# A change to a kernel

A Trainium2 kernel in raw Bass. Each change is traced through the code before it is run; then its result is given, and at the end why.

## The inputs

From the reference program:

~~~python
kernel_name = 'mk_conv_preact_d2_conv_nchw64_704276'
_drawn_inputs = setup_inputs
def setup_inputs(seed: int = 0):
    np.random.seed(seed)
    _w = jnp.asarray
    def _rec_inputs():
        import jax
        import jax.numpy as jnp
        _gk = jax.random.key(seed)
        x = -7.109e-05 + 0.9999 * jax.random.normal(jax.random.fold_in(_gk, 1), (16, 64, 256, 256), jnp.float32)
        return x
    x = _rec_inputs()
    def _L0_conv_setup():
        import jax, jax.numpy as jnp
        import numpy as np
        B, C, H, W, K = (16, 64, 256, 256, 7)
        PAD = K // 2
        HID = C // 4
        key = jax.random.key(seed)
        k_x, k_w1, k_w2 = jax.random.split(key, 3)
        x = jax.random.normal(k_x, (B, C, H, W), dtype=jnp.float32)
        w1 = jax.random.normal(k_w1, (C, HID), dtype=jnp.float32) * (1.0 / np.sqrt(C))
        b1 = jnp.zeros((HID,), dtype=jnp.float32)
        w2 = jax.random.normal(k_w2, (HID, C * K * K), dtype=jnp.float32) * (1.0 / np.sqrt(HID))
        b2 = jnp.zeros((C * K * K,), dtype=jnp.float32)
        return {'x': x, 'w1': w1, 'b1': b1, 'w2': w2, 'b2': b2}
    _L0_conv_all = _L0_conv_setup()
    _L0_conv_in = {k: v for k, v in _L0_conv_all.items() if k in ('w1', 'b1', 'w2', 'b2', )}
    del _L0_conv_all
    def _L1_conv_setup():
        import jax, jax.numpy as jnp
        import numpy as np
        BLOCK = 8
        BIT = 8
        def _dct_mat(n=BLOCK):
            i = np.arange(n)
            k = np.arange(n)[:, None]
            D = np.cos(np.pi * (2 * i + 1) * k / (2 * n))
            s = np.full((n, 1), np.sqrt(2.0 / n))
            s[0, 0] = np.sqrt(1.0 / n)
            return jnp.asarray((D * s).astype(np.float32))
        key = jax.random.key(seed)
        k1, _ = jax.random.split(key)
        N, C, H, W = (16, 64, 256, 256)
        x = jax.random.normal(k1, (N, C, H, W), dtype=jnp.float32)
        q_table = jnp.ones((8, 8), dtype=jnp.float32)
        return {'x': x, 'q_table': q_table, 'is_encoder': 1}
    _L1_conv_all = _L1_conv_setup()
    _L1_conv_in = {k: v for k, v in _L1_conv_all.items() if k in ('q_table', )}
    del _L1_conv_all
    return {
        "x": x,
        "L0_conv_w1": _L0_conv_in["w1"],
        "L0_conv_b1": _L0_conv_in["b1"],
        "L0_conv_w2": _L0_conv_in["w2"],
        "L0_conv_b2": _L0_conv_in["b2"],
        "L1_conv_q_table": _L1_conv_in["q_table"],
    }
def setup_inputs(seed=0):
    import zlib
    import numpy as np
    out = dict(_drawn_inputs(seed))
    spreads = {'L0_conv_b1': (0.0, 0.1), 'L0_conv_b2': (0.0, 0.1), 'L1_conv_q_table': (1.0, 0.2)}
    factors = {'L0_conv_w1': 33.651}
    for name, (base, spread) in spreads.items():
        noise = np.random.default_rng([zlib.crc32(name.encode()), seed]).standard_normal(out[name].shape)
        drawn = base * np.exp(spread * noise) if base else spread * noise
        out[name] = jnp.asarray(drawn.astype(out[name].dtype))
    for name, factor in factors.items():
        out[name] = (out[name] * factor).astype(out[name].dtype)
    return out
~~~

## The kernel

This version passes the check below. Parts that the changes do not touch are left out, as marked.

~~~python
from contextlib import ExitStack
import numpy as np
import concourse.bass as bass
from concourse import mybir
F32 = mybir.dt.float32
I8 = mybir.dt.int8
I32 = mybir.dt.int32
ALU = mybir.AluOpType
ACT = mybir.ActivationFunctionType
B, C, H, W = 16, 64, 256, 256
TAPS, PAD, HID = 7, 3, 16
NQ = TAPS * TAPS
EPS = 1e-5
P = 128
NCH = B * C
PAIRS = NCH // 2
BLK = 32
NBLK = H // BLK
PB = 2 * NBLK
SH = 3
HALO0 = SH * BLK
KP = HALO0 + SH * 2 * PAD
STEPS = -(-TAPS // SH)
WP = W + 2 * PAD
SLOTS = BLK + 2 * PAD
JOBS = C // 2
JS = 4
SLICES = -(-STEPS * SLOTS // JS)
NSLOT = SLICES * JS
HW = H * W
NH = 2
IMG = NH * W
DEEP = 4
GROUPS = PAIRS // DEEP
BG = JOBS // DEEP
MLP_STEPS = 8
LEAD = 2 * JOBS + MLP_STEPS
def constants():
    sel = np.zeros((NSLOT, NQ, KP), np.float32)
    def partition(shift, row):
        if row < 0:
            return HALO0 + 2 * PAD * shift + row + PAD
        if row >= BLK:
            return HALO0 + 2 * PAD * shift + PAD + row - BLK
        return BLK * shift + row
    for t in range(STEPS):
        for slot in range(SLOTS):
            edge = "top" if slot < PAD else "bottom" if slot >= PAD + BLK else ""
            m = slot if edge == "top" else slot - 2 * PAD if edge else slot - PAD
            for dy in range(TAPS):
                row = m + dy - PAD
                if edge == "top" and row < 0:
                    row = -row
                if edge == "bottom" and row >= BLK:
                    row = 2 * (BLK - 1) - row
                for s in range(SH):
                    dx = SH * t + s
                    if dx < TAPS:
                        sel[t * SLOTS + slot, dy * TAPS + dx, partition(s, row)] += 1
    sel = sel.reshape(SLICES, JS, NQ, KP).transpose(0, 2, 1, 3).reshape(SLICES, NQ, JS * KP)
    i, k = np.arange(8), np.arange(8)[:, None]
    d = np.cos(np.pi * (2 * i + 1) * k / 16) * np.where(k == 0, np.sqrt(1 / 8), np.sqrt(2 / 8))
    dct = np.kron(np.eye(P // 8), d.astype(np.float32).T).astype(np.float32)
    cols = np.zeros((P, 4 + HID), np.float32)
    cols[:, 0] = np.where(np.arange(P) % 8 == 0, -8.0, 0.0)
    cols[NQ // 2, 1] = 1.0
    cols[:HID, 4:] = np.eye(HID)
    return {"c_sel": np.ascontiguousarray(sel), "c_dct": dct, "c_cols": cols}
def build(nc, x, w1, b1, w2, b2, q_table, c_sel, c_dct, c_cols, out):
    x_rows = x.rearrange("b c h w -> (b c h) w")
    out_rows = out.rearrange("b c h w -> (b c h) w")
    PR = 2 * H
    with ExitStack() as ctx:
        def sb(name, shape, dt=F32):
            return ctx.enter_context(nc.sbuf_tensor(name, shape, dt))
        def psum(name, shape):
            return ctx.enter_context(nc.psum_tensor(name, shape, F32))
        def sem(name):
            return ctx.enter_context(nc.semaphore(name))
        xb = [sb(f"xb{i}", [P, PB * WP]) for i in range(DEEP)]
        xb3 = [t[:, :].rearrange("p (j w) -> p j w", w=WP) for t in xb]
        bt = sb("bt", [P, 2 * C * NSLOT])
        bands = bt[:, :].rearrange("p (c s) -> p c s", s=NSLOT)
        stage = [sb(f"stage{i}", [P, 2, STEPS, 3, BLK]) for i in range(2)]
        sel = [sb(f"sel{i}", [NQ, JS * KP]) for i in range(2)]
        wjob = [sb(f"wjob{i}", [NQ, C]) for i in range(2)]
        v = [sb(f"v{i}", [P, 2, IMG]) for i in range(DEEP)]
        y = [sb(f"y{i}", [P, 2, IMG]) for i in range(2)]
        xq = [sb(f"xq{i}", [P, 2, IMG], I8) for i in range(2)]
        o = [sb(f"o{i}", [P, 2, IMG]) for i in range(2)]
        invq = sb("invq", [P, IMG])
        q8 = sb("q8", [P, 8])
        dct = sb("dct", [P, P])
        cols = sb("cols", [P, 4 + HID])
        kern = sb("kern", [NQ, 2 * C])
        c0 = sb("c0", [P, 4 * C])
        ones = sb("ones", [P, P])
        avg = sb("avg", [P, P])
        neg1 = sb("neg1", [NQ, P])
        xs = [sb(f"xs{i}", [P, 2 * IMG]) for i in range(DEEP)]
        st = sb("st", [P, C, 6])
# ... lines 102 to 110 left out
        logits, sig, kmean = (sb(n, [NQ, C]) for n in ("logits", "sig", "kmean"))
# ... lines 112 to 125 left out
        ps_band = psum("ps_band", [P, IMG])
        ps_small = psum("ps_small", [P, IMG])
        consts_in = sem("consts_in")
        params_in = sem("params_in")
        consts_set = sem("consts_set")
# ... lines 131 to 133 left out
        w2q_ready = sem("w2q_ready")
# ... lines 135 to 140 left out
        deviations_ready = sem("deviations_ready")
        deviations_product = sem("deviations_product")
        var_chain = sem("var_chain")
# ... lines 144 to 151 left out
        kernel_chain = sem("kernel_chain")
# ... lines 153 to 156 left out
        kernels_ready = sem("kernels_ready")
        pair_in = [sem(f"pair_in{i}") for i in range(DEEP)]
        sel_in = [sem(f"sel_in{i}") for i in range(2)]
        wjob_ready = sem("wjob_ready")
# ... lines 161 to 179 left out
        gmom_product = sem("gmom_product")
        gmom_read = sem("gmom_read")
# ... lines 182 to 187 left out
        rstd1_done = sem("rstd1_done")
        def pair_n(i):
            return i + DEEP + 1
        def chan_n(i, ch):
            return 2 * (i + DEEP) + ch + 1
        def job_n(k):
            return k + 3
        block = ctx.enter_context(nc.Block())
        @block.sync
        def _(sp):
            sp.dma_start(dct[:, :], c_dct).then_inc(consts_in, 16)
            sp.dma_start(cols[:, :], c_cols).then_inc(consts_in, 16)
            for g in range(P // 8):
                sp.dma_start(q8[8 * g:8 * g + 8, :], q_table).then_inc(consts_in, 16)
            sp.dma_start(w2s, w2).then_inc(params_in, 16)
            sp.dma_start(w1b[:, :, :], w1.rearrange("(o c) h -> o c h", o=1).broadcast_to([NQ, C, HID]))\
              .then_inc(params_in, 16)
            sp.dma_start(b1b[:, :], b1.rearrange("(o h) -> o h", o=1).broadcast_to([NQ, HID])).then_inc(params_in, 16)
            with nc.allow_non_contiguous_dma(reason="a table of 3136 numbers, once"):
                sp.dma_start(b2s[:, :], b2.rearrange("(c q) -> q c", q=NQ)).then_inc(params_in, 16)
            def load_stat(j, buf):
                sp.wait_ge(stat_read, pair_n(j - DEEP))
                sp.dma_start(xs[buf][:, :].rearrange("p (u w) -> p u w", w=W),
                             x_rows[bass.ds(j * PR, PR), :].rearrange("(u p) w -> p u w", p=P))\
                  .then_inc(stat_in[buf], 16)
            def load_sel(k, par):
                sp.wait_ge(band_product, job_n(k - 2))
                sp.dma_start(sel[par][:, :], c_sel[bass.ds(k % JOBS % SLICES, 1), :, :].rearrange("o q n -> (o q) n"))\
                  .then_inc(sel_in[par], 16)
            def load_pair(i, buf):
                sp.wait_ge(conv_done, chan_n(i - DEEP, 1))
                to = slice(PAD, PAD + W)
                src = x_rows[bass.ds(i * PR, PR), :].rearrange("(j r) w -> r j w", r=BLK)
                sp.dma_start(xb3[buf][0:BLK, :, to], src).then_inc(pair_in[buf], 16)
                src = x_rows[bass.ds(i * PR + BLK - PAD, PR - BLK), :].rearrange("(j r) w -> r j w", r=BLK)
                sp.dma_start(xb3[buf][HALO0:HALO0 + PAD, 1:PB, to], src[0:PAD, :, :]).then_inc(pair_in[buf], 16)
                src = x_rows[bass.ds(i * PR + BLK, PR - BLK), :].rearrange("(j r) w -> r j w", r=BLK)
                sp.dma_start(xb3[buf][HALO0 + PAD:HALO0 + 2 * PAD, 0:PB - 1, to], src[0:PAD, :, :])\
                  .then_inc(pair_in[buf], 16)
            def shift_pair(i, buf):
                sp.wait_ge(padded, i + 1)
                for s in range(1, SH):
                    for rows, first in ((BLK, 0), (2 * PAD, HALO0)):
                        sp.dma_start(xb[buf][first + rows * s:first + rows * (s + 1), 0:PB * WP - s],
                                     xb[buf][first:first + rows, s:PB * WP]).then_inc(shifted[buf], 16)
            def store_pair(i, par):
                sp.wait_ge(o_ready, pair_n(i))
                sp.dma_start(out_rows[bass.ds(i * PR, PR), :].rearrange("(u p) w -> p u w", p=P),
                             o[par][:, :, :].rearrange("p c (u w) -> p (c u) w", w=W)).then_inc(out_sent[par], 16)
            def step(i, buf, stat=True, behind=True, pair=True, slices=True):
                if stat:
                    load_stat(i + LEAD + DEEP - 1, (buf - 1) % DEEP)
                shift_pair(i + 1, (buf + 1) % DEEP)
                if behind:
                    store_pair(i - 2, buf % 2)
                if pair:
                    load_pair(i + DEEP, buf)
                if slices:
                    load_sel(i + 2 + JOBS, buf % 2)
            with sp.Fori(0, LEAD // DEEP) as n:
                for k in range(DEEP):
                    load_stat(DEEP * n + k, k)
            for k in range(DEEP - 1):
                load_stat(LEAD + k, k)
            sp.wait_ge(xb_zeroed, DEEP)
            for k in range(DEEP):
                load_pair(k, k)
            for k in range(2):
                load_sel(JOBS + k, k)
            shift_pair(0, 0)
            stat_end, sel_end = PAIRS - LEAD - DEEP + 1, PAIRS - JOBS - 2
            for k in range(DEEP):
                step(k, k, behind=(k >= 2))
            with sp.Fori(1, stat_end // DEEP) as n:
                for k in range(DEEP):
                    step(DEEP * n + k, k)
# ... lines 264 to 279 left out
            for par in range(2):
                sp.wait_ge(out_sent[par], 16 * (PAIRS // 2 + 1))
        @block.gpsimd
        def _(pool):
            nc.gpsimd.memset(ones[:, :], 1.0).then_inc(consts_set, 1)
            nc.gpsimd.memset(avg[:, :], 1.0 / P).then_inc(consts_set, 1)
            nc.gpsimd.memset(neg1[:, :], -1.0).then_inc(consts_set, 1)
            pool.sem_inc(wjob_ready, 2)
            pool.sem_inc(staged, DEEP)
            pool.sem_inc(out_sent[0], 16)
            pool.sem_inc(out_sent[1], 16)
            for t in xb:
                nc.gpsimd.memset(t[:, :], 0.0).then_inc(xb_zeroed, 1)
            def copy_kernels(k, par):
                pool.wait_ge(kernels_ready, k // JOBS + 1)
                pool.wait_ge(band_product, job_n(k - 2))
                pool.sem_inc(waited_pool, 1)
                nc.gpsimd.tensor_copy(wjob[par][:, :], kern[:, bass.ds(k // JOBS % 2 * C, C)]).then_inc(wjob_ready, 1)
            def stage_bands(i, par):
                pool.wait_ge(conv_done, chan_n(i - 2, 1))
                pool.wait_ge(band_stored, (i // JOBS) * JOBS + (JOBS + 2))
                pool.sem_inc(waited_pool, 1)
                src = bands[0:KP, bass.ds((2 * i) % (2 * C), 2), 0:STEPS * SLOTS]\
                    .rearrange("p c (t s) -> p c t s", s=SLOTS)
                to = stage[par]
                for ch in range(2):
                    nc.gpsimd.tensor_copy(to[0:KP, ch, :, 0, 0:PAD], src[:, ch, :, 0:PAD])
                    nc.gpsimd.tensor_copy(to[0:KP, ch, :, 0, PAD:BLK], src[:, ch, :, 2 * PAD:PAD + BLK])
                    nc.gpsimd.tensor_copy(to[0:KP, ch, :, 1, :], src[:, ch, :, PAD:PAD + BLK])
                    nc.gpsimd.tensor_copy(to[0:KP, ch, :, 2, 0:BLK - PAD], src[:, ch, :, PAD:BLK])
                    last = nc.gpsimd.tensor_copy(to[0:KP, ch, :, 2, BLK - PAD:BLK], src[:, ch, :, PAD + BLK:SLOTS])
                last.then_inc(staged, 1)
            with pool.Fori(0, JOBS // 2) as n:
                for par in range(2):
                    copy_kernels(2 * n + par, par)
            with pool.Fori(0, (PAIRS - JOBS) // 2) as n:
                for par in range(2):
                    copy_kernels(2 * n + (par + JOBS), par)
                    stage_bands(2 * n + par, par)
            with pool.Fori((PAIRS - JOBS) // 2, PAIRS // 2) as n:
                for par in range(2):
                    stage_bands(2 * n + par, par)
        @block.tensor
        def _(pe):
            pe.sem_inc(conv_done, 2 * DEEP)
            pe.sem_inc(a_done, 2 * DEEP)
            pe.sem_inc(b_done, 2 * DEEP)
            pe.sem_inc(band_product, 2)
            pe.sem_inc(gmom_product, DEEP)
            pe.wait_ge(consts_set, 3)
            def mlp(b, part):
                if part == 1:
                    pe.wait_ge(row_means_ready, b + 1)
                    pe.matmul(ps_small[:, C:2 * C], avg[:, :], mp[:, :], start=True, stop=True)\
                      .then_inc(means_product, 1)
                if part == 2:
                    pe.wait_ge(deviations_ready, b + 1)
                    pe.matmul(ps_small[:, 2 * C:3 * C], ones[:, :], m2[:, :], start=True, stop=True)\
                      .then_inc(deviations_product, 1)
                if part == 6:
                    pe.wait_ge(kmean_ready, b + 1)
                    pe.matmul(ps_small[:, 3 * C:4 * C], neg1[:, :], kmean[:, :], start=True, stop=True)\
                      .then_inc(c0_product, 1)
            def band_job(k, par):
                pe.wait_ge(sel_in[par], (k // 2) * 16 + 16)
                pe.wait_ge(wjob_ready, job_n(k))
                pe.wait_ge(band_stored, job_n(k - 1))
                for s in range(JS):
                    last = pe.matmul(ps_band[0:KP, s * C:(s + 1) * C], sel[par][:, s * KP:(s + 1) * KP],
                                     wjob[par][:, :], start=True, stop=True)
                last.then_inc(band_product, 1)
            def conv(i, buf, ch):
                pe.wait_ge(v_ready, chan_n(i - 1, ch))
                order = [(1, (0, 1), 1), (2, (0, 1), 1), (0, (0,), 0), (3, (0,), 1), (0, (1,), 1), (3, (1,), 2)]
                for t in range(STEPS):
                    for c, us, kind in order:
                        j = ch * NBLK + c + 4 * us[0]
                        rhs = xb3[buf][0:KP, j:j + 4 * (len(us) - 1) + 1:4, SH * t:SH * t + W]
                        to = ps_conv[BLK * c:BLK * (c + 1), ch, us[0] * W:(us[-1] + 1) * W]
                        last = pe.matmul(to, stage[buf % 2][0:KP, ch, t, kind, :], rhs,
                                         start=(t == 0 and us[0] == 0), stop=(t == STEPS - 1),
                                         skip_group_check=True)
                last.then_inc(conv_done, 1)
            def dct_a(i, buf, ch):
                pe.wait_ge(v_ready, chan_n(i, ch))
                pe.wait_ge(y_ready, chan_n(i - 1, ch))
                for u in range(NH):
                    for wh in range(2):
                        src = v[buf][:, ch, u * W + wh * P:u * W + (wh + 1) * P]
                        to = ps_a[:, ch, (wh * NH + u) * P:(wh * NH + u + 1) * P]
                        last = pe.matmul(to, src, dct[:, :], start=True, stop=True)
                last.then_inc(a_done, 1)
            def dct_b(i, par, ch):
                pe.wait_ge(y_ready, chan_n(i, ch))
                pe.wait_ge(xq_ready, chan_n(i - 1, ch))
                for u in range(NH):
                    for wh in range(2):
                        src = y[par][:, ch, (wh * NH + u) * P:(wh * NH + u + 1) * P]
                        to = ps_b[:, ch, u * W + wh * P:u * W + (wh + 1) * P]
                        last = pe.matmul(to, src, dct[:, :], start=True, stop=True)
                last.then_inc(b_done, 1)
            def group_moments(i, par, kernels=None):
                pe.wait_ge(mom_ready, i + 1)
                pe.wait_ge(gmom_read, pair_n(i - 1))
                if kernels:
                    mlp(*kernels)
                pe.matmul(ps_small[:, 0:2], avg[:, :], mom[par][:, :], start=True, stop=True)\
                  .then_inc(gmom_product, 1)
            def step(i, buf, behind=True, jobs=True, kernels=None):
                pe.wait_ge(shifted[buf], i // DEEP * (16 * 2 * (SH - 1)) + 16 * 2 * (SH - 1))
                pe.wait_ge(staged, pair_n(i))
                conv(i, buf, 0)
                if behind:
                    group_moments(i - 1, 1 - buf % 2, kernels)
                if jobs:
                    band_job(i + JOBS, buf % 2)
                conv(i, buf, 1)
                if behind:
                    dct_pair(i - 1, (buf - 1) % DEEP)
            def dct_pair(i, buf):
                for ch in range(2):
                    dct_a(i, buf, ch)
                for ch in range(2):
                    dct_b(i, buf % 2, ch)
            pe.wait_ge(consts_in, 16 * (2 + P // 8))
            pe.wait_ge(params_in, 64)
            for c in range(C):
                last = pe.matmul(ps_conv[0:NQ, c // 32, (c % 32) * HID:(c % 32 + 1) * HID],
                                 w2s[:, c * NQ:(c + 1) * NQ], cols[0:HID, 4:4 + HID], start=True, stop=True)
            last.then_inc(w2q_product, 1)
            for part in range(MLP_STEPS):
                mlp(0, part)
            pe.wait_ge(w2q_ready, 1)
            with pe.Fori(0, JOBS // 2) as n:
                for par in range(2):
# ... lines 415 to 417 left out
            def mlp_steps(b):
                for s in range(MLP_STEPS):
                    step(JOBS * b + (JOBS - MLP_STEPS + s), s % DEEP, kernels=(b + 2, s))
# ... lines 421 to 426 left out
            with pe.Fori(1, B - 2) as b:
                with pe.Fori(0, BG - MLP_STEPS // DEEP) as g:
                    for k in range(DEEP):
                        step(JOBS * b + DEEP * g + k, k)
                mlp_steps(b)
            with pe.Fori((B - 2) * BG, (B - 1) * BG) as g:
                for k in range(DEEP):
                    step(DEEP * g + k, k)
            with pe.Fori((B - 1) * BG, GROUPS) as g:
                for k in range(DEEP):
                    step(DEEP * g + k, k, jobs=False)
            group_moments(PAIRS - 1, 1)
            dct_pair(PAIRS - 1, DEEP - 1)
        @block.scalar
        def _(act):
            act.sem_inc(v_ready, 2 * DEEP)
            act.sem_inc(y_ready, 2 * DEEP)
            act.sem_inc(band_stored, 2)
            def mlp(b, part):
                if part == 2:
                    act.wait_ge(gvar_ready, b + 1)
                    nc.scalar.activation(gstd[:, :], gvar[:, :], ACT.Sqrt).then_inc(gstd_ready, 1)
                if part == 3:
                    act.wait_ge(pre_ready, b + 1)
                    nc.scalar.activation(hidden[:, :], pre[:, :], ACT.Gelu).then_inc(hidden_ready, 1)
                if part == 4:
                    act.wait_ge(logits_ready, b + 1)
                    nc.scalar.activation(sig[:, :], logits[:, :], ACT.Sigmoid).then_inc(sig_ready, 1)
            def load_sel(k, par):
                act.wait_ge(band_product, job_n(k - 2))
                act.dma_start(sel[par][:, :], c_sel[bass.ds(k % JOBS % SLICES, 1), :, :].rearrange("o q n -> (o q) n"))\
                   .then_inc(sel_in[par], 16)
            def store_bands(k, guard):
                act.wait_ge(band_product, job_n(k))
                if guard is not None:
                    act.wait_ge(staged, pair_n(guard))
                to = bands[0:KP, bass.ds(((k // JOBS) % 2) * C, C), bass.ds(k % JOBS % SLICES * JS, JS)]
                nc.scalar.activation(to, ps_band[0:KP, 0:JS * C].rearrange("p (s c) -> p c s", c=C), ACT.Identity)\
                  .then_inc(band_stored, 1)
            def read_conv(i, buf, ch):
                act.wait_ge(conv_done, chan_n(i, ch))
                if ch == 0:
                    act.wait_ge(c0_ready, i // JOBS + 1)
                act.wait_ge(o_ready, pair_n(i - DEEP))
                nc.scalar.activation(v[buf][:, ch, :], ps_conv[:, ch, :], ACT.Identity,
                                     bias=c0[:, bass.ds((2 * i + ch) % (4 * C), 1)]).then_inc(v_ready, 1)
            def read_a(i, par, ch):
                act.wait_ge(a_done, chan_n(i, ch))
                act.wait_ge(b_done, chan_n(i - 2, ch))
                nc.scalar.activation(y[par][:, ch, :], ps_a[:, ch, :], ACT.Identity).then_inc(y_ready, 1)
            def sqrt(i, par):
                act.wait_ge(var1_ready, i + 1)
                nc.scalar.activation(std1[par][:, :], var1[par][:, :], ACT.Sqrt).then_inc(std1_ready, 1)
            def step(i, buf, behind=True, jobs=True, kernels=None):
                read_conv(i, buf, 0)
                if jobs:
                    store_bands(i + JOBS, i)
                read_conv(i, buf, 1)
                if behind:
                    sqrt(i - 1, 1 - buf % 2)
                    for ch in range(2):
                        read_a(i - 1, 1 - buf % 2, ch)
                if kernels:
                    mlp(*kernels)
            for k in range(2):
                load_sel(k, k)
            act.wait_ge(w2q_product, 1)
            nc.scalar.activation(w2q[:, :, :].rearrange("q c h -> q (c h)"),
                                 ps_conv[0:NQ, :, :].rearrange("q k n -> q (k n)"), ACT.Identity)\
              .then_inc(w2q_ready, 1)
            for part in range(MLP_STEPS):
                mlp(0, part)
# ... lines 499 to 506 left out
            def mlp_steps(b):
                for s in range(MLP_STEPS):
                    step(JOBS * b + (JOBS - MLP_STEPS + s), s % DEEP, kernels=(b + 2, s))
# ... lines 510 to 530 left out
        def _(dve):
# ... lines 532 to 536 left out
            pairs = lambda t: t[:, :].rearrange("p (g k) -> p g k", k=2)
            def chain(done, b, steps):
                def link(ins):
                    made.append(ins)
                    assert len(made) <= steps
                    ins.then_inc(done, 1)
                    dve.wait_ge(done, steps * b + len(made))
                made = []
                return link
            def stats(j, buf):
                dve.wait_ge(stat_in[buf], j // DEEP * 16 + 16)
                for ch in range(2):
                    last = v_.bn_stats(st[:, bass.ds(j % JOBS * 2 + ch, 1), :].rearrange("p o s -> p (o s)"),
                                       xs[buf][:, ch * IMG:(ch + 1) * IMG])
                last.then_inc(stat_read, 1)
            def mlp(b, part):
                if part == 0:
                    dve.wait_ge(stat_read, b * JOBS + (JOBS + DEEP))
                    mean_e, m2_e, mean_o, m2_o = (st[:, :, k] for k in (1, 2, 4, 5))
                    link = chain(mean_chain, b, 5)
# ... lines 557 to 560 left out
                    link(v_.tensor_tensor(mp[:, :], mean_e, mean_o, ALU.add))
                    v_.tensor_scalar(mp[:, :], mp[:, :], 0.5, None, ALU.mult).then_inc(row_means_ready, 1)
                if part == 1:
                    dve.wait_ge(means_product, b + 1)
# ... lines 565 to 582 left out
                if part == 3:
# ... lines 584 to 598 left out
                    link(v_.tensor_reduce(pre[:, :], by_unit, mybir.AxisListType.X, ALU.add))
                    v_.tensor_tensor(pre[:, :], pre[:, :], b1b[:, :], ALU.add).then_inc(pre_ready, 1)
                if part == 4:
                    dve.wait_ge(hidden_ready, b + 1)
                    link = chain(logit_chain, b, 2)
                    by_channel = prod[:, :].rearrange("q (c h) -> q c h", h=HID)
                    link(v_.tensor_tensor(by_channel, w2q[:, :, :],
                                          hidden[:, :].unsqueeze(1).broadcast_to([NQ, C, HID]), ALU.mult))
                    link(v_.tensor_reduce(logits[:, :], by_channel, mybir.AxisListType.X, ALU.add))
                    v_.tensor_tensor(logits[:, :], logits[:, :], b2s[:, :], ALU.add).then_inc(logits_ready, 1)
                if part == 5:
                    dve.wait_ge(sig_ready, b + 1)
                    link = chain(kernel_chain, b, 1)
                    link(v_.tensor_tensor(sig[:, :], sig[:, :], rstd[0:NQ, :], ALU.mult))
                    v_.tensor_tensor(kmean[:, :], sig[:, :], gmean[0:NQ, :], ALU.mult).then_inc(kmean_ready, 1)
                    v_.tensor_scalar(kern[:, bass.ds(b % 2 * C, C)], sig[:, :], cols[0:NQ, 1:2], None, ALU.add)\
                      .then_inc(kernels_ready, 1)
                if part == 6:
                    dve.wait_ge(c0_product, b + 1)
                    v_.tensor_copy(c0[:, bass.ds(b % 4 * C, C)], ps_small[:, 3 * C:4 * C]).then_inc(c0_ready, 1)
            def pad(i, buf):
                dve.wait_ge(pair_in[buf], i // DEEP * (16 * 3) + 16 * 3)
                for first, rows in ((0, BLK), (HALO0, 2 * PAD)):
                    t = xb3[buf][first:first + rows, :, :]
                    v_.tensor_copy(t[:, :, 0:PAD], t[:, :, 2 * PAD:PAD:-1])
                    last = v_.tensor_copy(t[:, :, PAD + W:WP], t[:, :, PAD + W - 2:W - 2:-1])
                last.then_inc(padded, 1)
            def moments(i, buf):
                par = buf % 2
                for ch in range(2):
                    dve.wait_ge(v_ready, chan_n(i, ch))
                    last = v_.bn_stats(bst[par][:, ch, :], v[buf][:, ch, :])
                last.then_inc(bst_done, 1)
                dve.wait_ge(bst_done, i + 1)
                dve.sem_inc(waited_dve, 1)
                v_.bn_aggr(mom[par][:, :], bst[par][:, :, :].rearrange("p c s -> p (c s)")).then_inc(aggr_done, 1)
                dve.wait_ge(aggr_done, i + 1)
                v_.scalar_tensor_tensor(mom[par][:, 1:2], mom[par][:, 0:1], mom[par][:, 0:1], mom[par][:, 1:2],
                                        ALU.mult, ALU.add).then_inc(mom_ready, 1)
            def variance(i, par):
                dve.wait_ge(gmom_product, pair_n(i))
                v_.tensor_copy(gmom[par][:, :], ps_small[:, 0:2]).then_inc(gmom_read, 1)
                dve.wait_ge(gmom_read, pair_n(i))
                v_.tensor_scalar(dcb[par][:, :], cols[:, 0:1], gmom[par][:, 0:1], None, ALU.mult)
                v_.scalar_tensor_tensor(nvar[par][:, :], gmom[par][:, 0:1], gmom[par][:, 0:1], gmom[par][:, 1:2],
                                        ALU.mult, ALU.subtract).then_inc(nvar_done, 1)
                dve.wait_ge(nvar_done, i + 1)
                v_.tensor_scalar(var1[par][:, :], nvar[par][:, :], -1.0, EPS, ALU.mult, ALU.add).then_inc(var1_ready, 1)
            def inverse_deviation(i, par):
                dve.wait_ge(std1_ready, i + 1)
                v_.reciprocal(r0[par][:, :], std1[par][:, :]).then_inc(r0_done, 1)
                dve.wait_ge(r0_done, i + 1)
                v_.scalar_tensor_tensor(nt[par][:, :], r0[par][:, :], r0[par][:, 0:1], var1[par][:, :],
                                        ALU.mult, ALU.mult).then_inc(nt1_done, 1)
                dve.wait_ge(nt1_done, i + 1)
                v_.tensor_scalar(nt[par][:, :], nt[par][:, :], -0.5, 1.5, ALU.mult, ALU.add).then_inc(nt2_done, 1)
                dve.wait_ge(nt2_done, i + 1)
                v_.tensor_tensor(rstd1[par][:, :], r0[par][:, :], nt[par][:, :], ALU.mult).then_inc(rstd1_done, 1)
            def quantize(i, par):
                for ch in range(2):
                    dve.wait_ge(b_done, chan_n(i, ch))
                    dc = ps_b[:, ch, 0:IMG:8]
                    v_.tensor_scalar(dc, dc, dcb[par][:, 0:1], None, ALU.add).then_inc(dc_done, 1)
                    dve.wait_ge(dc_done, 2 * i + (ch + 1))
                    if ch == 0:
                        dve.wait_ge(rstd1_done, i + 1)
                    v_.scalar_tensor_tensor(xq[par][:, ch, :], ps_b[:, ch, :], rstd1[par][:, 0:1], invq[:, :],
                                            ALU.mult, ALU.mult).then_inc(xq_ready, 1)
            def add(i, buf):
                par = buf % 2
                dve.wait_ge(xq_ready, chan_n(i, 1))
                dve.wait_ge(out_sent[par], (i // 2) * 16 + 16)
                v_.tensor_tensor(o[par][:, :, :], xq[par][:, :, :], v[buf][:, :, :], ALU.add).then_inc(o_ready, 1)
            def finish(i, buf):
                inverse_deviation(i, buf % 2)
                quantize(i, buf % 2)
                add(i, buf)
            def step(i, buf, behind=2, stat=True, ahead=True, kernels=None):
                if behind > 1:
                    finish(i - 2, (buf - 2) % DEEP)
                if behind > 0:
                    variance(i - 1, 1 - buf % 2)
                if kernels:
                    mlp(*kernels)
                if stat:
                    stats(i + LEAD, buf)
                if ahead:
                    pad(i + 2, (buf + 2) % DEEP)
                moments(i, buf)
            def mlp_steps(b, stat=True):
                for s in range(MLP_STEPS):
                    step(JOBS * b + (JOBS - MLP_STEPS + s), s % DEEP, stat=stat, kernels=(b + 2, s))
            dve.wait_ge(params_in, 64)
            dve.wait_ge(consts_in, 16 * (2 + P // 8))
            link = chain(invq_chain, 0, 1)
            link(v_.reciprocal(q8[:, :], q8[:, :]))
            for n in range(IMG // 8):
                last = v_.tensor_copy(invq[:, 8 * n:8 * n + 8], q8[:, :])
            last.then_inc(invq_ready, 1)
            for b in range(2):
                with dve.Fori(b * BG, (b + 1) * BG) as g:
                    for k in range(DEEP):
                        stats(DEEP * g + k, k)
                if b == 0:
                    dve.wait_ge(w2q_ready, 1)
                for part in range(MLP_STEPS):
                    mlp(b, part)
            with dve.Fori(2 * BG, LEAD // DEEP) as g:
                for k in range(DEEP):
                    stats(DEEP * g + k, k)
            dve.wait_ge(invq_ready, 1)
            pad(0, 0)
            pad(1, 1)
            for i in range(DEEP):
                step(i, i, i)
            with dve.Fori(1, BG - MLP_STEPS // DEEP) as g:
                for k in range(DEEP):
                    step(DEEP * g + k, k)
# ... lines 717 to 734 left out
_INS = ["x", "L0_conv_w1", "L0_conv_b1", "L0_conv_w2", "L0_conv_b2", "L1_conv_q_table"]
def kernel(**inputs):
# ... lines 737 to 740 left out
    for name, a in [(n, inputs[n]) for n in _INS] + list(constants().items()):
        a = np.ascontiguousarray(a)
        arrays[f"in_{name}"] = a
        args.append(nc.dram_tensor(f"in_{name}", a.shape, mybir.dt.from_np(a.dtype), kind="ExternalInput").ap())
    args.append(nc.dram_tensor("out_0", (B, C, H, W), F32, kind="ExternalOutput").ap())
# ... lines 746 to 749 left out
~~~

## The check

Each version is built for the chip and then run in the instruction-level simulator with its race detector on. The run must end, and the outputs must be finite and agree with the reference within bounds. A version can fail by a data race, a semaphore race, a deadlock, NaN or inf, wrong values, a read of memory that it has not written, or a refusal by the build. The simulator fills memory that was never written with NaN and refuses most reads of bytes that still belong to an earlier tile.

## Change 1, to the kernel above

~~~diff
--- before.py
+++ after.py
@@ -3,6 +3,7 @@
 import concourse.bass as bass
 from concourse import mybir
 F32 = mybir.dt.float32
+BF16 = mybir.dt.bfloat16
 I8 = mybir.dt.int8
 I32 = mybir.dt.int32
 ALU = mybir.AluOpType
@@ -27,6 +28,8 @@
 JS = 4
 SLICES = -(-STEPS * SLOTS // JS)
 NSLOT = SLICES * JS
+PART2 = 64
+KQ = PART2 + NQ
 HW = H * W
 NH = 2
 IMG = NH * W
@@ -58,6 +61,9 @@
                     if dx < TAPS:
                         sel[t * SLOTS + slot, dy * TAPS + dx, partition(s, row)] += 1
     sel = sel.reshape(SLICES, JS, NQ, KP).transpose(0, 2, 1, 3).reshape(SLICES, NQ, JS * KP)
+    bits = np.zeros((SLICES, KQ, JS * KP), np.uint16)
+    for first in (0, PART2):
+        bits[:, first:first + NQ] = sel * 0x3F80
     i, k = np.arange(8), np.arange(8)[:, None]
     d = np.cos(np.pi * (2 * i + 1) * k / 16) * np.where(k == 0, np.sqrt(1 / 8), np.sqrt(2 / 8))
     dct = np.kron(np.eye(P // 8), d.astype(np.float32).T).astype(np.float32)
@@ -65,7 +71,7 @@
     cols[:, 0] = np.where(np.arange(P) % 8 == 0, -8.0, 0.0)
     cols[NQ // 2, 1] = 1.0
     cols[:HID, 4:] = np.eye(HID)
-    return {"c_sel": np.ascontiguousarray(sel), "c_dct": dct, "c_cols": cols}
+    return {"c_sel": bits.view(np.int32), "c_dct": dct, "c_cols": cols}
 def build(nc, x, w1, b1, w2, b2, q_table, c_sel, c_dct, c_cols, out):
     x_rows = x.rearrange("b c h w -> (b c h) w")
     out_rows = out.rearrange("b c h w -> (b c h) w")
@@ -82,8 +88,8 @@
         bt = sb("bt", [P, 2 * C * NSLOT])
         bands = bt[:, :].rearrange("p (c s) -> p c s", s=NSLOT)
         stage = [sb(f"stage{i}", [P, 2, STEPS, 3, BLK]) for i in range(2)]
-        sel = [sb(f"sel{i}", [NQ, JS * KP]) for i in range(2)]
-        wjob = [sb(f"wjob{i}", [NQ, C]) for i in range(2)]
+        sel = [sb(f"sel{i}", [KQ, JS * KP], BF16) for i in range(2)]
+        wjob = [sb(f"wjob{i}", [KQ, 2 * C], BF16) for i in range(2)]
         v = [sb(f"v{i}", [P, 2, IMG]) for i in range(DEEP)]
         y = [sb(f"y{i}", [P, 2, IMG]) for i in range(2)]
         xq = [sb(f"xq{i}", [P, 2, IMG], I8) for i in range(2)]
@@ -92,7 +98,8 @@
         q8 = sb("q8", [P, 8])
         dct = sb("dct", [P, P])
         cols = sb("cols", [P, 4 + HID])
-        kern = sb("kern", [NQ, 2 * C])
+        kern = sb("kern", [KQ, 2 * 2 * C], BF16)
+        krest = [sb(f"krest{i}", [NQ, C]) for i in range(2)]
         c0 = sb("c0", [P, 4 * C])
         ones = sb("ones", [P, P])
         avg = sb("avg", [P, P])
@@ -212,7 +219,7 @@
                   .then_inc(stat_in[buf], 16)
             def load_sel(k, par):
                 sp.wait_ge(band_product, job_n(k - 2))
-                sp.dma_start(sel[par][:, :], c_sel[bass.ds(k % JOBS % SLICES, 1), :, :].rearrange("o q n -> (o q) n"))\
+                sp.dma_start(sel[par][:, :].bitcast(I32), c_sel[bass.ds(k % JOBS % SLICES, 1), :, :].rearrange("o q n -> (o q) n"))\
                   .then_inc(sel_in[par], 16)
             def load_pair(i, buf):
                 sp.wait_ge(conv_done, chan_n(i - DEEP, 1))
@@ -244,13 +251,15 @@
                     load_pair(i + DEEP, buf)
                 if slices:
                     load_sel(i + 2 + JOBS, buf % 2)
-            with sp.Fori(0, LEAD // DEEP) as n:
+            with sp.Fori(0, 2 * JOBS // DEEP) as n:
                 for k in range(DEEP):
                     load_stat(DEEP * n + k, k)
-            for k in range(DEEP - 1):
-                load_stat(LEAD + k, k)
             sp.wait_ge(xb_zeroed, DEEP)
-            for k in range(DEEP):
+            for k in range(2):
+                load_pair(k, k)
+            for j in range(2 * JOBS, LEAD + DEEP - 1):
+                load_stat(j, j % DEEP)
+            for k in range(2, DEEP):
                 load_pair(k, k)
             for k in range(2):
                 load_sel(JOBS + k, k)
@@ -284,6 +293,7 @@
             nc.gpsimd.memset(ones[:, :], 1.0).then_inc(consts_set, 1)
             nc.gpsimd.memset(avg[:, :], 1.0 / P).then_inc(consts_set, 1)
             nc.gpsimd.memset(neg1[:, :], -1.0).then_inc(consts_set, 1)
+            nc.gpsimd.memset(kern[:, :], 0.0).then_inc(consts_set, 1)
             pool.sem_inc(wjob_ready, 2)
             pool.sem_inc(staged, DEEP)
             pool.sem_inc(out_sent[0], 16)
@@ -294,7 +304,7 @@
                 pool.wait_ge(kernels_ready, k // JOBS + 1)
                 pool.wait_ge(band_product, job_n(k - 2))
                 pool.sem_inc(waited_pool, 1)
-                nc.gpsimd.tensor_copy(wjob[par][:, :], kern[:, bass.ds(k // JOBS % 2 * C, C)]).then_inc(wjob_ready, 1)
+                nc.gpsimd.tensor_copy(wjob[par][:, :], kern[:, bass.ds(k // JOBS % 2 * (2 * C), 2 * C)]).then_inc(wjob_ready, 1)
             def stage_bands(i, par):
                 pool.wait_ge(conv_done, chan_n(i - 2, 1))
                 pool.wait_ge(band_stored, (i // JOBS) * JOBS + (JOBS + 2))
@@ -326,7 +336,7 @@
             pe.sem_inc(b_done, 2 * DEEP)
             pe.sem_inc(band_product, 2)
             pe.sem_inc(gmom_product, DEEP)
-            pe.wait_ge(consts_set, 3)
+            pe.wait_ge(consts_set, 4)
             def mlp(b, part):
                 if part == 1:
                     pe.wait_ge(row_means_ready, b + 1)
@@ -345,8 +355,10 @@
                 pe.wait_ge(wjob_ready, job_n(k))
                 pe.wait_ge(band_stored, job_n(k - 1))
                 for s in range(JS):
-                    last = pe.matmul(ps_band[0:KP, s * C:(s + 1) * C], sel[par][:, s * KP:(s + 1) * KP],
-                                     wjob[par][:, :], start=True, stop=True)
+                    to = ps_band[0:KP, s * C:(s + 1) * C]
+                    pe.matmul(to, sel[par][:, s * KP:(s + 1) * KP], wjob[par][:, 0:C], start=True, stop=False)
+                    last = pe.matmul(to, sel[par][0:NQ, s * KP:(s + 1) * KP], wjob[par][0:NQ, C:2 * C],
+                                     start=False, stop=True)
                 last.then_inc(band_product, 1)
             def conv(i, buf, ch):
                 pe.wait_ge(v_ready, chan_n(i - 1, ch))
@@ -389,18 +401,16 @@
                 pe.wait_ge(shifted[buf], i // DEEP * (16 * 2 * (SH - 1)) + 16 * 2 * (SH - 1))
                 pe.wait_ge(staged, pair_n(i))
                 conv(i, buf, 0)
+                conv(i, buf, 1)
                 if behind:
+                    dct_a(i - 1, (buf - 1) % DEEP, 0)
                     group_moments(i - 1, 1 - buf % 2, kernels)
+                    dct_a(i - 1, (buf - 1) % DEEP, 1)
                 if jobs:
                     band_job(i + JOBS, buf % 2)
-                conv(i, buf, 1)
                 if behind:
-                    dct_pair(i - 1, (buf - 1) % DEEP)
-            def dct_pair(i, buf):
-                for ch in range(2):
-                    dct_a(i, buf, ch)
-                for ch in range(2):
-                    dct_b(i, buf % 2, ch)
+                    for ch in range(2):
+                        dct_b(i - 1, 1 - buf % 2, ch)
             pe.wait_ge(consts_in, 16 * (2 + P // 8))
             pe.wait_ge(params_in, 64)
             for c in range(C):
@@ -436,7 +446,10 @@
                 for k in range(DEEP):
                     step(DEEP * g + k, k, jobs=False)
             group_moments(PAIRS - 1, 1)
-            dct_pair(PAIRS - 1, DEEP - 1)
+            for ch in range(2):
+                dct_a(PAIRS - 1, DEEP - 1, ch)
+            for ch in range(2):
+                dct_b(PAIRS - 1, 1, ch)
         @block.scalar
         def _(act):
             act.sem_inc(v_ready, 2 * DEEP)
@@ -454,7 +467,7 @@
                     nc.scalar.activation(sig[:, :], logits[:, :], ACT.Sigmoid).then_inc(sig_ready, 1)
             def load_sel(k, par):
                 act.wait_ge(band_product, job_n(k - 2))
-                act.dma_start(sel[par][:, :], c_sel[bass.ds(k % JOBS % SLICES, 1), :, :].rearrange("o q n -> (o q) n"))\
+                act.dma_start(sel[par][:, :].bitcast(I32), c_sel[bass.ds(k % JOBS % SLICES, 1), :, :].rearrange("o q n -> (o q) n"))\
                    .then_inc(sel_in[par], 16)
             def store_bands(k, guard):
                 act.wait_ge(band_product, job_n(k))
@@ -478,14 +491,15 @@
                 act.wait_ge(var1_ready, i + 1)
                 nc.scalar.activation(std1[par][:, :], var1[par][:, :], ACT.Sqrt).then_inc(std1_ready, 1)
             def step(i, buf, behind=True, jobs=True, kernels=None):
-                read_conv(i, buf, 0)
+                for ch in range(2):
+                    read_conv(i, buf, ch)
+                if behind:
+                    for ch in range(2):
+                        read_a(i - 1, 1 - buf % 2, ch)
                 if jobs:
                     store_bands(i + JOBS, i)
-                read_conv(i, buf, 1)
                 if behind:
                     sqrt(i - 1, 1 - buf % 2)
-                    for ch in range(2):
-                        read_a(i - 1, 1 - buf % 2, ch)
                 if kernels:
                     mlp(*kernels)
             for k in range(2):
@@ -608,11 +622,17 @@
                     v_.tensor_tensor(logits[:, :], logits[:, :], b2s[:, :], ALU.add).then_inc(logits_ready, 1)
                 if part == 5:
                     dve.wait_ge(sig_ready, b + 1)
-                    link = chain(kernel_chain, b, 1)
+                    link = chain(kernel_chain, b, 6)
                     link(v_.tensor_tensor(sig[:, :], sig[:, :], rstd[0:NQ, :], ALU.mult))
                     v_.tensor_tensor(kmean[:, :], sig[:, :], gmean[0:NQ, :], ALU.mult).then_inc(kmean_ready, 1)
-                    v_.tensor_scalar(kern[:, bass.ds(b % 2 * C, C)], sig[:, :], cols[0:NQ, 1:2], None, ALU.add)\
-                      .then_inc(kernels_ready, 1)
+                    at = b % 2 * (2 * C)
+                    link(v_.tensor_scalar(sig[:, :], sig[:, :], cols[0:NQ, 1:2], None, ALU.add))
+                    link(v_.tensor_copy(kern[0:NQ, bass.ds(at, C)], sig[:, :]))
+                    link(v_.tensor_tensor(krest[0][:, :], sig[:, :], kern[0:NQ, bass.ds(at, C)], ALU.subtract))
+                    link(v_.tensor_copy(kern[PART2:KQ, bass.ds(at, C)], krest[0][:, :]))
+                    link(v_.tensor_tensor(krest[1][:, :], krest[0][:, :], kern[PART2:KQ, bass.ds(at, C)],
+                                          ALU.subtract))
+                    v_.tensor_copy(kern[0:NQ, bass.ds(at + C, C)], krest[1][:, :]).then_inc(kernels_ready, 1)
                 if part == 6:
                     dve.wait_ge(c0_product, b + 1)
                     v_.tensor_copy(c0[:, bass.ds(b % 4 * C, C)], ps_small[:, 3 * C:4 * C]).then_inc(c0_ready, 1)
@@ -676,36 +696,40 @@
             def step(i, buf, behind=2, stat=True, ahead=True, kernels=None):
                 if behind > 1:
                     finish(i - 2, (buf - 2) % DEEP)
+                late = kernels and kernels[1] == 0
+                if stat and not late:
+                    stats(i + LEAD, buf)
+                if ahead:
+                    pad(i + 2, (buf + 2) % DEEP)
+                moments(i, buf)
                 if behind > 0:
                     variance(i - 1, 1 - buf % 2)
                 if kernels:
                     mlp(*kernels)
-                if stat:
+                if stat and late:
                     stats(i + LEAD, buf)
-                if ahead:
-                    pad(i + 2, (buf + 2) % DEEP)
-                moments(i, buf)
             def mlp_steps(b, stat=True):
                 for s in range(MLP_STEPS):
                     step(JOBS * b + (JOBS - MLP_STEPS + s), s % DEEP, stat=stat, kernels=(b + 2, s))
             dve.wait_ge(params_in, 64)
             dve.wait_ge(consts_in, 16 * (2 + P // 8))
+            dve.wait_ge(consts_set, 4)
             link = chain(invq_chain, 0, 1)
             link(v_.reciprocal(q8[:, :], q8[:, :]))
             for n in range(IMG // 8):
                 last = v_.tensor_copy(invq[:, 8 * n:8 * n + 8], q8[:, :])
             last.then_inc(invq_ready, 1)
-            for b in range(2):
-                with dve.Fori(b * BG, (b + 1) * BG) as g:
-                    for k in range(DEEP):
-                        stats(DEEP * g + k, k)
-                if b == 0:
-                    dve.wait_ge(w2q_ready, 1)
-                for part in range(MLP_STEPS):
-                    mlp(b, part)
-            with dve.Fori(2 * BG, LEAD // DEEP) as g:
+            with dve.Fori(0, BG) as g:
                 for k in range(DEEP):
                     stats(DEEP * g + k, k)
+            dve.wait_ge(w2q_ready, 1)
+            for part in range(MLP_STEPS):
+                mlp(0, part)
+                for k in range(DEEP):
+                    stats(JOBS + DEEP * part + k, k)
+            for part in range(MLP_STEPS):
+                mlp(1, part)
+                stats(2 * JOBS + part, part % DEEP)
             dve.wait_ge(invq_ready, 1)
             pad(0, 0)
             pad(1, 1)
~~~

### Trace

1. The diff, in order.
 - A `BF16` name, `PART2 = 64`, `KQ = 113`.
 - `c_sel` becomes bf16 bit patterns viewed as int32.
 - `sel` is [113, 456] bf16, `wjob` [113, 128] bf16, `kern` [113, 256] bf16; `krest` (two, [49, 64] fp32) is new.
 - The `sel` loads on SP and ACT go through a `bitcast(I32)`.
 - The SP prologue reorders `load_stat` and `load_pair`.
 - Pool adds a memset of `kern`; PE and DVE wait for `consts_set` 4.
 - `copy_kernels` copies 128 columns.
 - `band_job` uses two matmuls per slot into `ps_band`.
 - The PE, ACT and DVE steps are reordered.
 - `mlp` part 5 splits the kernel into three bf16 pieces.
 - The DVE prologue interleaves `stats` with `mlp`.

2. Constants. KP = 96 + 18 = 114, so JS * KP = 456 uint16, or 228 int32. The tile's 456 bf16 bitcast to I32 is also 228 wide, with 113 rows on both sides. Each (slot, dy, dx) adds one row, so `sel` holds 0 or 1, and `sel * 0x3F80` is 0 or bf16 1.0. Rows 49..63 are zeros from `np.zeros`. Shapes and values agree.

3. Who writes `kern` rows 49..63, and columns C..2C of rows 64..112? `nc.gpsimd.memset(kern[:, :], 0.0)` does, as the fourth increment of `consts_set`. DVE waits for 4 before its later writes, and Pool reads only after `kernels_ready`, which follows that wait. No uninitialised byte reaches `wjob`.

4. `band_job`: the first matmul contracts 113 rows (high piece at 0..48, middle piece at 64..112) with start=True; the second contracts 49 rows with the low piece and start=False on the same columns. The Trainium skill's PSUM page says a first matmul clears bits over the whole bank, not data. Slot 1's start therefore clears slot 0's bits only after slot 0 has both products. The sums survive.

5. Stat prologue. SP loads j = 0..63, then pairs 0 and 1, then 64..74, then pairs 2 and 3. DVE runs stats 0..31, then 32 + 4 * part + k up to 63, then 64..71. At `mlp(1, 0)` the wait is 32 + 36 = 68 and `stat_read` has 64 plus its initial DEEP, if the left-out code gives that preset as `load_stat` requires. In the steady state, stats(32b + 24 + 72) reuses slot 0 of `st`; `late` keeps that one after part 0, whose wait (b + 2) * 32 + 36 is met by the preceding step. No cycle appears here.

6. Step order and deadlock. At step i PE needs `mom_ready` i from DVE step i - 1; ACT's `read_a(i - 1)` needs `dct_a`, whose second half follows `group_moments`; DVE's `finish(i - 2)` needs products of PE step i - 1 and the root from ACT step i - 1. `variance(i - 1)` needs PE's moment product of step i, which needs only DVE step i - 1. Each edge points backward or to an earlier instruction, so no deadlock follows from the printed lines.

7. Does anything still separate PE writes to `ps_small` from `mlp` reads of it? Formerly `moments(i)` followed `mlp`, so PE's `pe.wait_ge(mom_ready, i + 1)` in the next step also covered the read. Now `moments(i)` precedes it. Take part 6 at step 30: DVE does moments(30), variance(29), then `v_.tensor_copy(c0[...], ps_small[:, 3 * C:4 * C])`. PE at step 31 waits for `mom_ready` 31, raised by moments(30), and `gmom_read` for pair 29, raised by variance(29). Both precede the copy. Part 7 has no PE wait, then PE writes `ps_small[:, 0:2]` in the same 2 KiB bank.

8. Could another wait close step 7? `c0_ready` is asked by ACT only for image 2, at pair 64. `shifted` for pair 31 comes from `pad(31)` in DVE step 29; `staged` rests on `conv_done` and `band_stored`; `v_ready` and `y_ready` precede ACT's `mlp`. None follows the copy. The two accesses touch different columns but share a bank, and the skill's PSUM rule counts banks by quadrant. This is an unordered bank access, though two convolutions and a `dct_a` usually put time between the two.

9. Part 5, in order. Six links: scaling, adding the centre, high copy, first subtraction, middle copy, second subtraction; `chain(kernel_chain, b, 6)` agrees. The middle copy reads partitions 0..48 and writes 64..112, a one-input move. The second subtraction is `v_.tensor_tensor(krest[1][:, :], krest[0][:, :], kern[PART2:KQ, bass.ds(at, C)], ALU.subtract)`. Its first SBUF input starts at partition 0 and its second at partition 64.

10. Is that operand pair legal? The Trainium skill, VectorE, § Two Vector instructions with no wait between them, states that the compiler back end compares the start partitions of `tensor_tensor`'s SBUF inputs and refuses the instruction with NCC_IBIR297 when they differ. Here 0 differs from 64, on every schedule. The `link` wait after it answers the hang described there, but not the operand refusal. By contrast, the first subtraction reads `sig` and `kern[0:NQ]`, both from partition 0, and is fine.

11. Remaining places. `krest` and `sig` are rewritten only by DVE. The halves of `kern` are 128 columns each, and the half for image b + 2 was last read for image b's jobs. `dct_a` and `dct_b` at the tail match the old order. SBUF shrinks or grows only slightly.

12. Ranking. The mixed start partitions of the second subtraction come first: they are fixed in the instruction, and a build for the chip would meet them before anything runs. The `ps_small` bank left unordered by moving `moments` ahead of `mlp` comes second, at simulation. The forecast is a refusal by the build. The doubt is whether this build applies the back end's operand comparison; if not, the bank conflict remains.

Verdict before the run: the build refuses it (chance of passing: 17 in 100).

### Result

The version failed with a data race.

~~~text
PsumBankConflict: PSUM bank conflict (core 0): PE WRITE(ps_small) and the earlier DVE READ(ps_small) both use PSUM bank 7, partitions 0-31, and nothing orders them: the earlier instruction is DVE instruction #910 and engine PE is only synchronized with DVE instructions through #906.
Prior Instruction I-7967 : DVE TensorCopy wait:S[deviations_ready]>=3 out=[dt.float32@dm_set:[[64, 128], [1, 64]]] in=[dt.float32@ps_small_set+128:[[512, 128], [1, 64]]]  update:S[var_chain]++1
Current Instruction I-2574 :  PE Matmult wait:S[gmom_read]>=30 out=[dt.float32@ps_small_set:[[512, 128], [1, 2]]] in=[dt.float32@mom0_set:[[2, 128], [1, 2]], dt.float32@avg_set:[[128, 128], [1, 128]]] start_tensor_calc=True stop_tensor_calc=True tile_size=(128, 128) tile_position=(0, 0)  update:S[gmom_product]++1
~~~

## Trying a fix

Step 7 found it. `gmom_read` 30 belongs to `group_moments(26)` at PE step 27. DVE instruction #910, reading `ps_small` columns 128 to 191, is likely part 2 at step 26, where step 7 took part 6. Its own wait is `deviations_ready` 3; PE knows only #906.

~~~diff
--- before.py
+++ after.py
@@ -702,9 +702,11 @@
                 if ahead:
                     pad(i + 2, (buf + 2) % DEEP)
-                moments(i, buf)
+                if not kernels:
+                    moments(i, buf)
                 if behind > 0:
                     variance(i - 1, 1 - buf % 2)
                 if kernels:
                     mlp(*kernels)
+                    moments(i, buf)
                 if stat and late:
                     stats(i + LEAD, buf)
~~~

In the `mlp` steps `mom_ready` now follows every `ps_small` read of that step, so PE's existing wait covers parts 2 and 6 alike; other steps keep the early `moments`. `variance` still precedes `mlp`, so PE's moment product stays ordered before those reads. No count changes, and `variance(i - 1)` needs only `moments(i - 1)`, so no cycle arises. What remains is a later fault hidden by this one, or a left-out line. Chance of passing: 83 in 100.

The patched version passed the check.

The run confirms that the patch cures this race in the simulator; it was not run on a chip. It adds more order than needed: `moments` gives up its early place in all eight `kernels` steps, though parts 2 and 6 alone lack a covering wait. That the read is part 2's, and that the wait for `deviations_ready` covers part 1's, rests partly on left-out lines. "needs only `moments(i - 1)`" is false: `group_moments` also waits for `gmom_read` and follows `conv(i)`; neither needs `moments(i)`.

## Why change 1 failed

The deciding rule, from the message and the PSUM page, is that two engines need an order between accesses to one bank and quadrant, even at different columns. In the passing kernel `moments` came after `mlp` in each DVE step, so PE's wait for `mom_ready` protected these reads.

A chip would be harmed if the accesses overlapped: collisions raise an error and reads mostly return wrong data. How often they would overlap was not measured.

The trace in hindsight. Step 10 states the page's rule correctly, but the forecast that step 12 drew from it was wrong. For `v_.tensor_tensor(krest[1][:, :], krest[0][:, :], kern[PART2:KQ, bass.ds(at, C)],` it put the VectorE page's NCC_IBIR297 refusal first, though it named the doubt whether this build applies it. The failing version was built and simulated, and the patched version keeps the line. The page says that the compiler back end refuses it; this check's build did not, and neither run settles the chip. The linked wait does answer the page's hang condition.

Steps 7 and 8 had the right mechanism, but examined only part 6, at steps 30 and 31, while the run stopped at the earlier part 2. Asking which parts read `ps_small`, and which have a PE wait in the following step, would have led there: PE's `mlp` has branches only for parts 1, 2 and 6, so parts 3 and 7 add none. Step 12 then ranked this race second, although no wait closed it.

Step 11 was also wrong that `sig` is rewritten only by DVE: ACT rewrites it for each image with `nc.scalar.activation(sig[:, :], logits[:, :], ACT.Sigmoid)`, but only after `logits_ready`, which DVE raises after its uses for the image before, so this slip hid no fault.

Step 6 was wrong that PE's moment product of step i needs only DVE step i - 1: both convolutions of pair i and `dct_a(i - 1, (buf - 1) % DEEP, 0)` come before it on PE, and they also wait for ACT, SP and Pool. None of those waits needs DVE step i, so its finding of no deadlock stands.

To carry over. When a reorder moves a semaphore's increment ahead of a PSUM access that it used to cover, check each such access against the next access by another engine to the same bank and quadrant, whatever its columns. An unclosed bank race should not be ranked below a refusal that is stated only for the compiler back end, when it is not known that the check's build applies it.
